# Causal grouped-query attention with low-rank keys and values, plus gated feed-forward

A Trainium2 kernel in raw Bass, and a series of changes to it. Each change is traced through the code, then its result is given.

The first phase runs four chunks of 512 rows: it normalises and transposes the input, projects keys and values through a ring of four PSUM banks, and accumulates a gated feed-forward in four more banks. Operands are split into a high half, copied by ScalarE, and a low half, subtracted by VectorE or GpSimd, and TensorE multiplies two split operands in the three `PASSES`. The second phase walks 128 query-block units in the order of `PRODUCTS`, with `S` for scores, `T` for transposes, `PV` for values, `W` for the output product and `Q` for query projection. ScalarE, VectorE and GpSimd follow the lists in `ORDERS`, which a small timing model computes while the kernel is being built. All order between engines comes from counting semaphores such as `w_hi`, `w_split`, `q_done`, `q_split` and `oT_hi`.

## The inputs

The reference program's inputs, by name, type and shape:

~~~text
L0_attn_hidden_states: float32 [2, 1024, 512]
L0_attn_Wq: float32 [4096, 512]
L0_attn_Wkr: float32 [512, 512]
L0_attn_Wdk: float32 [512, 512]
L0_attn_Wupk: float32 [512, 512]
L0_attn_Wupv: float32 [1024, 512]
L0_attn_Wo: float32 [512, 4096]
L0_ffn_W_gate: float16 [1792, 512]
L0_ffn_W_up: float16 [1792, 512]
L0_ffn_W_down: float16 [512, 1792]
~~~

## The kernel

This version passes the check below. Parts that the changes do not touch are left out, as marked.

~~~python
import itertools
from contextlib import ExitStack
import concourse.bass as bass
from concourse import mybir
F32 = mybir.dt.float32
F32R = mybir.dt.float32r
F16 = mybir.dt.float16
BF16 = mybir.dt.bfloat16
ACT = mybir.ActivationFunctionType
ALU = mybir.AluOpType
AX = mybir.AxisListType
HI, LO = 0, 1
PASSES = ((HI, HI), (HI, LO), (LO, HI))
P = 128
B, S, D = 2, 1024, 512
HEADS, KVH, DH = 32, 8, 128
GRP = HEADS // KVH
HALF = DH // 2
RH = 32
KC = D // P
C = 512
CC = C // P
M = 1792
MB = M // P
TB = S // P
CHUNK = 512
CT = CHUNK // P
CHUNKS = B * S // CHUNK
FFW = 3 * C
EPS = 1e-5
MASKED = -1e30
RING = 4
G_XT = 0
G_CT = G_XT + KC
G_KR = G_CT + CC
G_KN = G_KR + KVH // 2
G_V = G_KN + KVH // 2
GROUPS = G_V + 2 * CT
STORED = range(G_KR, GROUPS)
TURNS = KVH // 2
SPLITS = GROUPS - TURNS
def split_no(n):
    return n + 1 if n < G_KR else n + 1 - TURNS
def stores_upto(slot, n):
    return sum(4 if m < G_V else 1 for m in STORED if m % RING == slot and m <= n)
UNITS = B * KVH * TB
BATCH = KVH * TB
EARLY = 2
AHEAD = 4
SPLIT_BLOCKS = 8
KB = 1024
SHORT = 6 * P
def unit_kv(n):
    return n // TB
ORDER = (3, 2, 1, 0, 4, 6, 5, 7)
def unit_block(n):
    return ORDER[n % TB]
def key_blocks(n):
    return unit_block(n) + 1
def first_key_block(n):
    return sum(key_blocks(m) for m in range(n))
def query_of(n, j):
    return n // AHEAD * AHEAD + j
def score_parts(W):
    return 1 if W <= 512 else 2
PLACES = (("S", 0, 0.0), ("W", 0, 0.15), ("S", 1, 0.2), ("S", 2, 0.3), ("S", 3, 0.7), ("Q", 0, 1.0))
LAG = 3
OPENING = [("Q", 0, 0), ("Q", 1, 0), ("Q", 2, 0), ("S", 0, 0), ("Q", 3, 0), ("S", 0, 1), ("Q", 4, 0),
           ("S", 0, 2), ("Q", 5, 0), ("S", 0, 3)]
def product_order(units):
    out = []
    for k in range(units + 2):
        blocks = key_blocks(k - 1) if 1 <= k <= units else 0
        tiles = []
        for j in range(blocks + LAG):
            tiles += [("T", k - 1, j)] * (j < blocks)
            tiles += [("PV", k - 1, j - LAG)] * (LAG <= j)
        tiles = tiles[:2 * blocks]
        first_pv = min(LAG, blocks)
        step = [(i + 0.5, 1, e) for i, e in enumerate(tiles)]
        for order, (kind, j, place) in enumerate(PLACES):
            n = k + {"S": 0, "Q": AHEAD, "W": -2}[kind]
            if kind == "Q" and k < EARLY:
                continue
            if 0 <= n < units:
                at = place * len(tiles) if k >= EARLY else 0.0
                if kind == "W":
                    at = min(at, first_pv + 0.4)
                step.append((at, 2 if at >= len(tiles) else 0, order, (kind, n, j)))
        step = [e[-1] for e in sorted(step, key=lambda e: (e[0], e[1], e[2] if len(e) > 3 else 0))]
        if k == 0:
            step = OPENING
        out += step
    return out
PRODUCTS = product_order(UNITS)
def is_last(kind, n, j):
    return kind == "PV" and j == key_blocks(n) - 1
URGENT = {"T": 0, "PV": 0, "W": 0, "NORM": 0, "INV": 1, "QL": 1, "EXP": 2, "S": 2, "Q": 3}
def followers(kind, n, j):
    cols = key_blocks(n) * P / 1000
    if kind == "S":
        return [("dve", "S", n, j, 1.04 * cols + 0.08, 0.1), ("act", "EXP", n, j, 0.98 * cols + 0.15, 0.2),
                ("dve", "INV", n, j, 0.12, 0.06), ("pool", "NORM", n, j, 1.83 * cols + 0.03, 0.05)]
    if kind == "Q":
        return [("dve", "Q", n, j, 1.97, 0.05), ("pool", "Q", n, j, 1.1, 0.1),
                ("act", "QL", n, j, 0.55, 0.1), ("pool", "QL", n, j, 1.1, 0.1)]
    if kind == "W":
        return [("dve", "W", n, j, 0.61, 0.1)]
    if kind == "T" or is_last(kind, n, j):
        return [("act", kind, n, j, 0.53, 0.08), ("dve", kind, n, j, 0.61, 0.1)]
    return []
def product_needs(kind, n, j, tiles):
    if kind == "Q":
        return [("dve", "Q", n - 1, 0)] if n >= AHEAD else []
    if kind == "W":
        return [("dve", "PV", n, key_blocks(n) - 1)]
    if kind == "S":
        head = n * GRP + j - 2
        return [("pool", "QL", query_of(n, j), 0)] + ([("dve", "S", head // GRP, head % GRP)] if head >= 0 else [])
    if kind == "T":
        return [("pool", "NORM", n, GRP - 1)] + [("dve", "T", *t) for t in tiles[-2:-1]]
    return [("dve", "T", n, j)] + ([("dve", "W", n - 1, 0)] if j == 0 and n else [])
def product_cost(kind, n, j):
    if kind == "S":
        return max(3 * key_blocks(n) * P * 0.00045, 0.33)
    return {"Q": 2.72, "T": 0.44, "PV": 0.72, "W": 2.72}[kind]
def orders():
    engines = ("act", "dve", "pool")
    ready = {e: [] for e in engines}
    busy = dict.fromkeys(engines, False)
    done, taken, tiles = {}, {e: [] for e in engines}, []
    pe_free, at, calendar, serial = 0.0, 0, [(0.0, 0, "pe", None)], itertools.count(1)
    def note(t, what, item):
        heapq_push(calendar, (t, next(serial), what, item))
    while calendar:
        now, _, what, item = calendar.pop(0)
        if what == "ready":
            ready[item[0][0]].append((URGENT[item[0][1]], now, next(serial), item))
        elif what == "free":
            busy[item] = False
        elif what == "done":
            done[item[0][:4]] = now
            if item[1:]:
                note(now + 0.08, "ready", item[1:])
        while at < len(PRODUCTS) and pe_free <= now + 1e-9:
            event = PRODUCTS[at]
            needs = product_needs(*event, tiles)
            if any(d not in done for d in needs):
                break
            begin = max([pe_free] + [done[d] + 0.1 for d in needs])
            if begin > now + 1e-9:
                note(begin, "pe", None)
                break
            at += 1
            if event[0] == "T":
                tiles.append(event[1:])
            pe_free = begin + product_cost(*event)
            note(pe_free, "pe", None)
            chain = followers(*event)
            if chain:
                note(pe_free + 0.2, "ready", chain)
        for e in engines:
            if ready[e] and not busy[e]:
                chain = min(ready[e])[-1]
                ready[e].remove(min(ready[e]))
                busy[e] = True
                taken[e].append(chain[0][1:4])
                note(now + chain[0][4], "free", e)
                note(now + chain[0][4] + chain[0][5], "done", chain)
    return taken
def heapq_push(calendar, entry):
    calendar.append(entry)
    calendar.sort(key=lambda x: x[:2])
ORDERS = orders()
def wait(engine, signal, count):
    if count > 0:
        engine.wait_ge(signal, count)
def program(nc, a, scr, out):
    with ExitStack() as ctx:
        edge = -(-nc.sbuf_base // 64) * 64
        def sb(name, offset, shape, dt=F32):
            return nc.alloc_sbuf_tensor_at(name, shape, dt, offset=edge + offset)
        def sem(name):
            return ctx.enter_context(nc.semaphore(name))
# ... lines 185 to 203 left out
        hT = sb("hT", 73 * KB, [P, 2, 2, 512], F32R)
        pT = sb("pT", 3 * KB, [P, 4, 2, 512], F32R)
        oT = sb("oT", 19 * KB, [P, 2, 512], F32R)
        prob = [sb("short_prob", 23 * KB, [P, GRP, SHORT]), sb("long_prob", 35 * KB, [P, GRP, S])]
        acc = sb("acc", 51 * KB, [P, TB, D])
        late_qT = sb("late_qT", 67 * KB, [P, GRP, 2, 512], F32R)
        wkr = sb("wkr", 83 * KB, [P, 2, KC, 512], F32R)
        x_in = sb("x_in", 99 * KB, [P, CT, D])
        xn = sb("xn", 107 * KB, [P, CT, D])
        wdk = sb("wdk", 115 * KB, [P, 2, KC, C], F32R)
        wupk = sb("wupk", 131 * KB, [P, 2, CC, 512], F32R)
        cT = sb("cT", 147 * KB, [P, 2, CC, CHUNK], F32R)
        wupv = sb("wupv", 163 * KB, [P, 2, 2, CC, 512], F32R)
# ... lines 217 to 232 left out
        with ExitStack() as banks:
            ring = [banks.enter_context(nc.psum_tensor(f"ring{i}", [P, 512], F32)) for i in range(RING)]
            down = [banks.enter_context(nc.psum_tensor(f"down{i}", [P, 512], F32)) for i in range(CT)]
        with ExitStack() as banks:
            qb, ob, ptb0, ptb1 = (banks.enter_context(nc.psum_tensor(x, [P, 512], F32))
                                  for x in ("qb", "ob", "ptb0", "ptb1"))
            scores = [banks.enter_context(nc.psum_tensor(f"scores{i}", [P, 1024], F32)) for i in range(2)]
# ... lines 240 to 313 left out
        GE = B * KVH
        def load_wq(sp, m):
            ge, h = m // TB, m % GRP
            if m >= 2:
                sp.wait_ge(q_done, m - 1 if m >= AHEAD + 2 else m - AHEAD + 1)
            sp.dma_start(wq[:, m % 2].bitcast(F32).rearrange("p x k d -> p (x k d)"),
                         scr["w"][ge % KVH * 4 + h // 2, :, h % 2].rearrange("p x d -> p (x d)"))\
                .then_inc(wq_loaded[m % 2], 16)
        def load_k(sp, ge):
            if ge >= 2:
# ... lines 324 to 345 left out
        def load_queries_x(sp, b, x):
            if b:
                sp.wait_ge(q_done, b * BATCH - TB + x * AHEAD + AHEAD)
            sp.dma_start(x2T[:, x].bitcast(F32).rearrange("p a k s -> p (a k s)"),
                         scr["xT"][b * 2 + x].rearrange("p a k s -> p (a k s)")).then_inc(x_ready[x], 16)
        def load_acc(sp, b, i):
            sp.dma_start(acc[:, i], scr["ffn"][b * TB + i]).then_inc(acc_ready[i], 16)
        def store_out(sp, b, n):
            sp.wait_ge(acc_done, (b + 1) * BATCH - TB + n + 1)
            sp.dma_start(out[b, :, unit_block(n)], acc[:, unit_block(n)]).then_inc(out_stored, 16)
        def query_bank(n):
            if n < AHEAD + EARLY:
                return first_qb[n % AHEAD]
            return qb
        def turning(n):
            if 0 < n < AHEAD:
                return prob[1][:, n, 0:512], prob[1][:, n, 512:1024]
            return q_cos[:], q_sin[:]
        def early_x(sp):
            sp.wait_ge(emptied, (CHUNKS - 1) * GROUPS + G_KN)
            sp.wait_ge(xT_stored, 16 * 2)
            load_queries_x(sp, 0, 0)
        def early_keys(sp):
            sp.wait_ge(emptied, (CHUNKS - 1) * GROUPS + G_KR)
            for s in range(RING):
                sp.wait_ge(stored[s], 16 * stores_upto(s, GROUPS) * 2)
            load_k(sp, 0)
            sp.dma_start(qtab[:], a["qtab"]).then_inc(tab2, 16)
        def early_rest(sp, m):
# ... lines 375 to 384 left out
            elif m in (5, 6):
                sp.dma_start(x2T[:, 1, m - 5].bitcast(F32).rearrange("p k s -> p (k s)"),
                             scr["xT"][1, :, m - 5].rearrange("p k s -> p (k s)")).then_inc(opening_loaded, 16)
            elif m == MB - 1:
                for h in range(2):
                    sp.dma_start(opening_wq[:, h].bitcast(F32).rearrange("p x k d -> p (x k d)"),
                                 scr["w"][1, :, h].rearrange("p x d -> p (x d)")).then_inc(opening_loaded, 16)
                load_wo_b(sp, 0)
        def begin_heads(sp):
            for x in range(2):
                sp.wait_ge(wq_loaded[x], 16)
            sp.wait_ge(opening_loaded, 64)
            for x in range(2):
                sp.sem_inc(wq_loaded[x], 16)
# ... lines 399 to 405 left out
            load_v(sp, 1)
            sp.wait_ge(q_done, AHEAD)
            load_k(sp, 1)
        def keys_sync(sp):
            def load_x(c):
                wait(sp, xn_ready, c * CT)
                sp.dma_start(x_in[:], a["x"][c]).then_inc(x_loaded, 16)
            def load_tab(c):
                wait(sp, emptied, (c - 1) * GROUPS + G_KN)
                sp.dma_start(ktab[:], a["ktab"][c]).then_inc(tab_loaded, 16)
            def load_ff(c, m, o):
                wait(sp, down_cast, c * MB + m - 1)
                sp.dma_start(ff_raw[:, o], a["ffw"][m]).then_inc(ff_loaded[o], 16)
            def fetch_w(c, u):
                wait(sp, w_kept_lo, c * SPLIT_BLOCKS + u - 1)
                sp.dma_start(w_raw2[:, u % 2 * 2:u % 2 * 2 + 2], a["wqo"][c * SPLIT_BLOCKS + u])\
                    .then_inc(w_fetched[u % 2], 16)
# ... lines 423 to 427 left out
            def chunk(c, last=False):
                wait(sp, emptied, c * GROUPS + G_CT)
                sp.dma_start(scr["xT"][c].rearrange("p a k s -> p (a k s)"),
                             xT[:].bitcast(F32).rearrange("p a k s -> p (a k s)")).then_inc(xT_stored, 16)
                load_ff(c, 0, 0)
                load_ff(c, 1, 1)
                if last:
                    early_keys(sp)
                else:
                    load_x(c + 1)
                for n in STORED:
                    s = n % RING
                    if n == G_KN:
                        early_x(sp) if last else load_tab(c + 1)
                    if n == G_V + 6:
                        load_ff(c, 2, 0)
                    if n < G_KN:
                        wait(sp, k_split, c * TURNS + n - G_KR + 1)
                    else:
                        wait(sp, emptied, c * GROUPS + n + 1)
                    if n < G_V:
                        for q in range(4):
                            if n < G_KN:
                                head, row = 2 * (n - G_KR) + q % 2, q // 2 * HALF
                            else:
                                head, row = 2 * (n - G_KN) + q // 2, q % 2 * HALF + RH
                            sp.dma_start(scr["k"][head, row:row + RH, c], stage[q * RH:(q + 1) * RH, s].bitcast(F32))\
                                .then_inc(stored[s], 16)
                    else:
                        t, v = (n - G_V) // 2, (n - G_V) % 2
                        sp.dma_start(scr["v"][v, :, :, c * CT + t], stage[:, s].bitcast(F32)).then_inc(stored[s], 16)
                wait(sp, w_split, len(pieces))
                wait(sp, wk_split, len(key_pieces))
                wait(sp, ff_stored, c * 16)
                sp.dma_start(ff_out[:], a["x"][c]).then_inc(res_loaded, 16)
                for m in range(2, MB + 1):
                    if 2 < m < MB:
                        load_ff(c, m, m % 2)
                    u = m - 7
                    if 0 <= u:
                        keep_w(c, u)
                    if -2 <= u < SPLIT_BLOCKS - 2:
                        fetch_w(c, u + 2)
                    if last:
                        early_rest(sp, m)
# ... lines 473 to 489 left out
        def keys_gpsimd(pool):
            nc.gpsimd.memset(power[:], -0.5).then_inc(ident_ready, 1)
            nc.gpsimd.memset(ident[:], 0.0).then_inc(ident_ready, 1)
            wait(pool, ident_ready, 2)
# ... lines 494 to 496 left out
            def rstd_of(c):
                for h in range(2):
                    wait(pool, ln_step, c * 4 + 2 * h + 2)
                    nc.gpsimd.tensor_tensor(rstd[:, 2 * h:2 * h + 2], var_eps[:, 2 * h:2 * h + 2],
                                            power[:, 2 * h:2 * h + 2], ALU.pow).then_inc(rstd_ready, 1)
            def turn(c):
                for i in range(TURNS):
                    kc, ks = k_cos[:, i % 2], k_sin[:, i % 2]
                    wait(pool, emptied, c * GROUPS + G_KR + i + 1)
                    nc.gpsimd.tensor_tensor(kc, kc, ks, ALU.add).then_inc(k_turned, 1)
            rstd_of(0)
# ... lines 508 to 511 left out
            for n, (_, src, hi, lo) in enumerate(key_pieces):
                wait(pool, wk_hi, n + 1)
                nc.gpsimd.tensor_tensor(lo, src, hi.bitcast(F32), ALU.subtract).then_inc(wk_split, 1)
            for c in range(CHUNKS):
                turn(c)
                if c + 1 < CHUNKS:
                    rstd_of(c + 1)
        def keys_scalar(act):
            def split_weights(some, done):
                for loaded, src, hi, _ in some:
                    wait(act, w_loaded[loaded], 16)
                    nc.scalar.activation(hi, src, ACT.Copy).then_inc(done, 1)
            def cast_gate_up(c, m, o):
                wait(act, ff_loaded[o], (c * MB + m + (2 - o)) * 8)
# ... lines 526 to 528 left out
            def cast_down(c, m, o):
                wait(act, down_done, c * MB + m - 1)
                nc.scalar.activation(ff_w[:, o, 2 * C:], ff_raw[:, o, 2 * C:], ACT.Copy)\
                    .then_inc(down_cast, 1)
            def gate(c, m, o):
# ... lines 534 to 537 left out
                wait(act, down_done, c * MB + m - 1)
                nc.scalar.activation(hT[:, o, HI], h32[:], ACT.Copy).then_inc(h_hi, 1)
            def keep_hi(c, u2, p):
                wait(act, w_fetched[p], c * (8 * SPLIT_BLOCKS) + u2 * 16 + 16)
                wait(act, w_kept[p], c * (8 * SPLIT_BLOCKS) + u2 * 16)
                for s in (2 * p, 2 * p + 1):
                    wait(act, stored[s], (c + 1) * (16 * stores_upto(s, GROUPS)))
                nc.scalar.activation(stage[:, 2 * p:2 * p + 2, HI], w_raw2[:, 2 * p:2 * p + 2], ACT.Copy)\
                    .then_inc(w_kept_hi, 1)
            def chunk(c):
                for n in range(G_XT, GROUPS):
                    if c == 0:
                        if n < G_CT:
                            split_weights(pieces[n:n + 1], w_hi)
                        elif n in (G_CT, G_CT + 1):
                            split_weights(key_pieces[n - G_CT:n - G_CT + 1], wk_hi)
                        elif n in (G_KR, G_KR + 1):
                            split_weights(pieces[KC + n - G_KR:KC + n - G_KR + 1], w_hi)
                    if n == G_CT + 2 and c:
                        store_ff(c - 1)
                    if n == G_V:
                        cast_gate_up(c, 0, 0)
                    if n == G_V + 2:
                        cast_gate_up(c, 1, 1)
                    if n == G_V + 4:
                        cast_down(c, 0, 0)
                    if n >= G_KR:
                        s = n % RING
                        if n < G_KR + RING:
                            wait(act, w_kept[s // 2], c * (8 * SPLIT_BLOCKS))
                        wait(act, stored[s], c * (16 * stores_upto(s, GROUPS)) + 16 * stores_upto(s, n - 1))
                    if G_KR <= n < G_KN:
                        wait(act, k_turned, c * TURNS + n - G_KR + 1)
                        nc.scalar.activation(stage[:, s, HI], k_cos[:, (n - G_KR) % 2], ACT.Copy).then_inc(k_hi, 1)
                        continue
                    wait(act, group_done, c * GROUPS + n + 1)
                    if n < G_CT:
                        if n == 0:
                            wait(act, xT_stored, c * 16)
                        dst = xT[:, HI, n - G_XT]
                    elif n < G_KR:
                        dst = cT[:, HI, n - G_CT]
                    else:
                        dst = stage[:, s, HI]
                    nc.scalar.activation(dst, ring[n % RING][:], ACT.Copy).then_inc(hi_ready, 1)
                for m2 in range(0, 2):
                    for o in range(2):
                        gate(c, m2 * 2 + o, o)
                        cast_gate_up(c, m2 * 2 + (o + 2), o)
                        cast_down(c, m2 * 2 + (o + 1), 1 - o)
                for u2 in range(0, SPLIT_BLOCKS // 2):
                    for o in range(2):
                        gate(c, u2 * 2 + (o + 4), o)
                        cast_gate_up(c, u2 * 2 + (o + 6), o)
                        cast_down(c, u2 * 2 + (o + 5), 1 - o)
                        keep_hi(c, u2, o)
                gate(c, MB - 2, 0)
                cast_down(c, MB - 1, 1)
                gate(c, MB - 1, 1)
            def store_ff(c):
                wait(act, ff_copied, c * CT + CT)
                act.dma_start(scr["ffn"][c * CT:c * CT + CT].rearrange("t p d -> p t d"), ff_out[:])\
                    .then_inc(ff_stored, 16)
# ... lines 601 to 603 left out
        def keys_vector(dve):
            def split_weights(ns):
                for n in ns:
                    _, src, hi, lo = pieces[n]
                    wait(dve, w_hi, n + 1)
                    nc.vector.tensor_tensor(lo, src, hi.bitcast(F32), ALU.subtract).then_inc(w_split, 1)
            def split_lo(c, n, hi, lo):
                wait(dve, hi_ready, c * SPLITS + split_no(n))
                nc.vector.tensor_tensor(lo, ring[n % RING][:], hi.bitcast(F32), ALU.subtract)\
                    .then_inc(emptied, 1)
            def hidden(c, m, o):
                wait(dve, up_done, c * MB + m + 1)
                wait(dve, silu_ready, c * MB + m + 1)
                wait(dve, h_split, c * MB + m)
                nc.vector.tensor_tensor(h32[:], ring[2 + o][:], silu[:], ALU.mult).then_inc(h_ready, 1)
                wait(dve, h_hi, c * MB + m + 1)
                nc.vector.tensor_tensor(hT[:, o, LO], h32[:], hT[:, o, HI].bitcast(F32), ALU.subtract)\
                    .then_inc(h_split, 1)
            def norm_stats(c, t):
                nc.vector.bn_stats(stats[:, t], x_in[:, t])
# ... lines 624 to 631 left out
            def normalise(c, h):
                wait(dve, rstd_ready, c * 2 + h + 1)
                for t in (2 * h, 2 * h + 1):
                    nc.vector.tensor_scalar(xn[:, t], x_in[:, t], mv[:, t, 0:1], rstd[:, t:t + 1],
                                            ALU.subtract, ALU.mult).then_inc(xn_ready, 1)
            def first_norm():
                for h in range(2):
# ... lines 639 to 644 left out
            def next_norm(c, n):
# ... lines 646 to 651 left out
                else:
                    if n == CT + 2:
                        wait(dve, group_done, c * GROUPS - GROUPS + G_CT)
                    normalise(c, n - CT - 2)
            def projections(c):
                for n in range(G_XT, GROUPS):
                    if c == 0 and n in (G_KR, G_KR + 1):
                        split_weights((KC + n - G_KR,))
                    elif c and n == G_CT:
                        finish_ffn(c - 1)
                    if G_KR <= n < G_KN:
                        turn_keys(c, n - G_KR)
                        if n > G_KR:
                            keys_lo(c, n - G_KR - 1)
                        continue
                    dst = xT[:, :, n - G_XT] if n < G_CT else cT[:, :, n - G_CT] if n < G_KR else stage[:, n % RING]
                    split_lo(c, n, dst[:, HI], dst[:, LO])
                    if c == 0 and n < G_CT:
                        split_weights((n - G_XT,))
                    if n == G_KN:
                        keys_lo(c, TURNS - 1)
                    if n >= G_V and c + 1 < CHUNKS:
                        next_norm(c + 1, n - G_V)
            def turn_keys(c, i):
                bank, kc, ks = ring[(G_KR + i) % RING], k_cos[:, i % 2], k_sin[:, i % 2]
                if i == 0:
                    wait(dve, tab_loaded, c * 16 + 16)
                wait(dve, group_done, c * GROUPS + G_KR + i + 1)
                wait(dve, k_split, c * TURNS + i - 1)
                nc.vector.tensor_tensor(ks[0:HALF], bank[HALF:P], ktab[HALF:P, 1], ALU.mult)
                nc.vector.tensor_tensor(ks[HALF:P], bank[0:HALF], ktab[0:HALF, 1], ALU.mult)
                nc.vector.tensor_tensor(kc, bank[:], ktab[:, 0], ALU.mult).then_inc(emptied, 1)
            def keys_lo(c, i):
                s = (G_KR + i) % RING
                wait(dve, k_hi, c * TURNS + i + 1)
                nc.vector.tensor_tensor(stage[:, s, LO], k_cos[:, i % 2], stage[:, s, HI].bitcast(F32),
                                        ALU.subtract).then_inc(k_split, 1)
            def keep_lo(c, m, p):
                wait(dve, w_kept_hi, c * SPLIT_BLOCKS + m + 1)
# ... lines 691 to 703 left out
            def finish_ffn(c):
                wait(dve, down_done, c * MB + MB)
                wait(dve, res_loaded, c * 16 + 16)
                for t in range(CT):
                    nc.vector.tensor_tensor(ff_out[:, t], down[t][:], ff_out[:, t], ALU.add)\
                        .then_inc(ff_copied, 1)
# ... lines 710 to 714 left out
        def keys_tensor(pe):
            def products(n, c, pairs, out=None):
                wait(pe, emptied, c * GROUPS + n + 1 - RING)
                for i, (l, r) in enumerate(pairs):
                    mm = nc.tensor.matmul(ring[n % RING][:], l, r, start=(i == 0), stop=(i == len(pairs) - 1))
                mm.then_inc(group_done, 1)
            def transposes(n, c, blocks):
                wait(pe, emptied, c * GROUPS + n + 1 - RING)
                for i, src in enumerate(blocks):
                    mm = nc.tensor.transpose(ring[n % RING][:, i * P:(i + 1) * P], src, ident[:])
                mm.then_inc(group_done, 1)
            def gate_up(c, m, o, first=False):
                wait(pe, gate_up_cast, c * MB + m + 1)
                wait(pe, h_ready, c * MB + m - 1)
                for side, done in ((0, gate_done), (1, up_done)):
# ... lines 730 to 732 left out
                    for i in range(2 * KC):
                        mm = nc.tensor.matmul(ring[2 * side + o][:], w[:, (i // 2) * P:(i // 2 + 1) * P],
                                              xT[:, i % 2, i // 2], start=(i == 0), stop=(i == 2 * KC - 1))
                    mm.then_inc(done, 1)
            def project_down(c, m, o, first=False, last=False):
                wait(pe, down_cast, c * MB + m + 1)
                wait(pe, h_split, c * MB + m + 1)
                for t in range(CT):
                    for part in (HI, LO):
                        mm = nc.tensor.matmul(down[t][:], hT[:, o, part, t * P:(t + 1) * P],
                                              ff_w[:, o, 2 * C:3 * C],
                                              start=(first and part == HI), stop=(last and part == LO))
                mm.then_inc(down_done, 1)
            wait(pe, ident_ready, 3)
            for c in range(CHUNKS):
# ... lines 748 to 752 left out
                else:
                    for t in range(CT):
                        wait(pe, xn_ready, t + 1)
                        for k in range(KC):
                            mm = nc.tensor.transpose(ring[k][:, t * P:(t + 1) * P], xn[:, t, k * P:(k + 1) * P], ident[:])
                            if t == CT - 1:
                                mm.then_inc(group_done, 1)
                for m in range(CC):
                    wait(pe, emptied, c * GROUPS + G_CT + m + 1 - RING)
                    for k in range(KC):
                        if m == 0:
                            wait(pe, emptied, c * GROUPS + G_XT + k + 1)
                            wait(pe, w_split, k + 1)
                        for i, (w, x) in enumerate(PASSES):
                            mm = nc.tensor.matmul(ring[(G_CT + m) % RING][:], wdk[:, w, k, m * P:(m + 1) * P],
                                                  xT[:, x, k], start=(k == 0 and i == 0),
                                                  stop=(k == KC - 1 and i == len(PASSES) - 1))
                    mm.then_inc(group_done, 1)
                wait(pe, wk_split, 1)
                for q in range(KVH // 2):
                    products(G_KR + q, c, [(wkr[:, w, k, q * P:(q + 1) * P], xT[:, x, k])
                                            for k in range(KC) for w, x in PASSES])
                wait(pe, emptied, c * GROUPS + G_KR)
                wait(pe, wk_split, 2)
                for q in range(KVH // 2):
                    products(G_KN + q, c, [(wupk[:, w, k, q * P:(q + 1) * P], cT[:, x, k])
                                            for k in range(CC) for w, x in PASSES])
                wait(pe, w_split, len(pieces))
                for t in range(CT):
                    for v in range(2):
# ... lines 783 to 821 left out
        def heads_gpsimd(pool):
            for kind, n, h in ORDERS["pool"]:
# ... lines 824 to 829 left out
                elif kind == "Q":
                    pool.wait_ge(q_read, n + 1)
                    qc, qs = turning(n)
                    nc.gpsimd.tensor_tensor(qc, qc, qs, ALU.add).then_inc(q_turned, 1)
                elif kind == "QL":
                    pool.wait_ge(q_hi, n + 1)
                    q = qT[n // AHEAD % 2][:, n % GRP]
                    nc.gpsimd.tensor_tensor(q[:, LO], turning(n)[0], q[:, HI].bitcast(F32), ALU.subtract)\
                        .then_inc(q_split, 1)
        def heads_scalar(act):
            for kind, n, j in ORDERS["act"]:
                if kind == "EXP":
                    hd, W = n * GRP + j, key_blocks(n) * P
                    act.wait_ge(max_ready, hd + 1)
                    if hd > 7:
                        act.wait_ge(inv_ready, hd - 7)
                    nc.scalar.activation(prob[n % 2][:, j, 0:W], prob[n % 2][:, j, 0:W], ACT.Exp,
                                         bias=nmax[:, hd % 8:hd % 8 + 1], scale=-1.0,
                                         accum_out=rsum[:, hd % 8:hd % 8 + 1]).then_inc(exp_done, 1)
                elif kind == "QL":
                    act.wait_ge(q_turned, n + 1)
                    nc.scalar.activation(qT[n // AHEAD % 2][:, n % GRP, HI], turning(n)[0], ACT.Copy)\
                        .then_inc(q_hi, 1)
                elif kind == "T":
                    t = first_key_block(n) + j
                    if t == 0:
                        act.wait_ge(ff_stored, 16 * CHUNKS)
                        act.wait_ge(w_kept_lo, SPLIT_BLOCKS * CHUNKS)
                        for p in range(2):
                            act.wait_ge(w_kept[p], 8 * SPLIT_BLOCKS * CHUNKS)
                    act.wait_ge(t_done, t + 1)
                    nc.scalar.activation(pT[:, t % 4, HI], ptb[t % 2][:], ACT.Copy).then_inc(pT_hi, 1)
                elif is_last(kind, n, j):
                    act.wait_ge(o_done, n + 1)
                    nc.scalar.activation(oT[:, HI], ob[:], ACT.Copy).then_inc(oT_hi, 1)
        def heads_vector(dve):
            dve.wait_ge(tab2, 16)
            dve.wait_ge(const, 2)
            for kind, n, j in ORDERS["dve"]:
                if kind == "S":
                    hd, W = n * GRP + j, key_blocks(n) * P
                    if hd == 0:
                        for p in range(2):
                            dve.wait_ge(w_kept[p], 8 * SPLIT_BLOCKS * CHUNKS)
                        for x in range(RING):
                            dve.wait_ge(stored[x], 16 * stores_upto(x, GROUPS) * CHUNKS)
                        dve.wait_ge(xT_stored, 16 * CHUNKS)
                    dve.wait_ge(s_done, hd + 1)
                    if hd > 7:
                        dve.wait_ge(exp_done, hd - 7)
                    nc.vector.memset(seen[:, hd % 8:hd % 8 + 1], 0.0)
                    parts = score_parts(W)
                    nc.vector.tensor_tensor_reduce(
                        prob[n % 2][:, j, 0:W].rearrange("p (a c) -> p a c", a=parts),
                        scores[hd % 2][:, 0:parts * 512].rearrange("p (a c) -> p a c", a=parts)[:, :, 0:W // parts],
                        mask[:, S - W:].rearrange("p (a c) -> p a c", a=parts), -1.0, 3e38, ALU.add, ALU.min,
                        nmax[:, hd % 8:hd % 8 + 1]).then_inc(max_ready, 1)
                elif kind == "Q":
                    x = n // AHEAD % 2 * CHUNK
                    cos, sin = (qtab[:, i, x:x + CHUNK] for i in range(2))
                    dve.wait_ge(q_done, n + 1)
                    if n >= AHEAD:
                        dve.wait_ge(q_split, 1 if n == AHEAD else n)
                    elif n == 1:
                        dve.wait_ge(xT_stored, 16 * CHUNKS)
                    bank = query_bank(n)
                    qc, qs = turning(n)
                    nc.vector.tensor_tensor(qs[0:HALF], bank[HALF:P], sin[HALF:P], ALU.mult)
                    nc.vector.tensor_tensor(qs[HALF:P], bank[0:HALF], sin[0:HALF], ALU.mult)
                    nc.vector.tensor_tensor(qc, bank[:], cos, ALU.mult).then_inc(q_read, 1)
                elif kind == "T":
                    t = first_key_block(n) + j
                    dve.wait_ge(pT_hi, t + 1)
                    nc.vector.tensor_tensor(pT[:, t % 4, LO], ptb[t % 2][:], pT[:, t % 4, HI].bitcast(F32),
                                            ALU.subtract).then_inc(pT_split, 1)
                elif is_last(kind, n, j):
                    dve.wait_ge(oT_hi, n + 1)
                    nc.vector.tensor_tensor(oT[:, LO], ob[:], oT[:, HI].bitcast(F32), ALU.subtract)\
                        .then_inc(o_split, 1)
                elif kind == "W":
                    i_b = unit_block(n)
                    if n % BATCH < TB:
                        dve.wait_ge(acc_ready[i_b], (n // BATCH + 1) * 16)
                    dve.wait_ge(w_done, n + 1)
                    nc.vector.tensor_tensor(acc[:, i_b], ob[:], acc[:, i_b], ALU.add)\
                        .then_inc(acc_done, 1)
                elif kind == "INV":
                    hd = n * GRP + j
                    dve.wait_ge(exp_done, hd + 1)
                    if hd > 7:
                        dve.wait_ge(normed, hd - 7)
                    nc.vector.reciprocal(rinv[:, hd % 8:hd % 8 + 1], rsum[:, hd % 8:hd % 8 + 1])\
                        .then_inc(inv_ready, 1)
        def heads_tensor(pe):
            for kind, n, j in PRODUCTS:
                e, i = unit_kv(n), unit_block(n)
                if kind == "Q":
                    x = n // AHEAD % 2
                    if n % BATCH in (0, AHEAD):
                        pe.wait_ge(x_ready[x], (n // BATCH + 1) * 16)
                    w_q = wq[:, n % 2]
                    if n in (2, 3):
                        w_q = opening_wq[:, n - 2]
                        pe.wait_ge(opening_loaded, 64)
                    else:
                        pe.wait_ge(wq_loaded[n % 2], n // 2 * 16 + 16)
                    if n >= AHEAD:
                        pe.wait_ge(q_read, n if n >= AHEAD + EARLY else n - AHEAD + 1)
                    bank = query_bank(n)
                    for k in range(KC):
                        for m, (w, p) in enumerate(PASSES):
                            mm = nc.tensor.matmul(bank[:], w_q[:, w, k], x2T[:, x, p, k],
                                                  start=(k == 0 and m == 0),
                                                  stop=(k == KC - 1 and m == len(PASSES) - 1))
                    mm.then_inc(q_done, 1)
                elif kind == "S":
                    hd, W = n * GRP + j, key_blocks(n) * P
                    if j == 0 and n % TB == 0:
                        pe.wait_ge(k_loaded[e % 2], e // 2 * 32 + 32)
                    if n % AHEAD == 0:
                        pe.wait_ge(q_split, query_of(n, j) + 1)
                    if hd == 0:
                        pe.wait_ge(ff_copied, CHUNKS * CT)
# ... lines 953 to 957 left out
                    for x, y in PASSES:
                        for c in range(parts):
                            mm = nc.tensor.matmul(sc[:, c * 512:c * 512 + cols],
                                                  q[:, x, i % AHEAD * P:i % AHEAD * P + P],
                                                  kT[e % 2][:, y, c * cols:(c + 1) * cols],
                                                  start=(x == HI and y == HI), stop=(x == LO))
                    mm.then_inc(s_done, 1)
                elif kind == "T":
                    t = first_key_block(n) + j
# ... lines 967 to 970 left out
                    for h in range(GRP):
                        mm = nc.tensor.transpose(ptb[t % 2][:, h * P:(h + 1) * P],
                                                 prob[n % 2][:, h, j * P:(j + 1) * P], ident[:])
                    mm.then_inc(t_done, 1)
                elif kind == "PV":
                    t = first_key_block(n) + j
                    if t == 0:
                        pe.wait_ge(q_read, AHEAD + EARLY)
                    if j == 0:
                        if n:
# ... lines 981 to 988 left out
                    if is_last(kind, n, j):
                        mm.then_inc(o_done, 1)
                elif kind == "W":
                    pe.wait_ge(o_split, n + 1)
                    heads = (2, 3, 0, 1) if n % TB == TB - 1 else (0, 1, 2, 3)
                    for h in heads:
                        if n % TB == 0 and h == 0:
                            pe.wait_ge(wo_a_loaded[e % 2], e // 2 * 16 + 16)
                        if n % TB == 0 and h == 2:
                            pe.wait_ge(wo_b_loaded, (e + 1) * 16)
                        w = wo_a[:, e % 2, h] if h < 2 else wo_b[:, h - 2]
                        for m, (x, y) in enumerate(PASSES):
                            mm = nc.tensor.matmul(ob[:], oT[:, x, h * P:(h + 1) * P], w[:, y],
                                                  start=(h == heads[0] and m == 0),
                                                  stop=(h == heads[-1] and m == len(PASSES) - 1))
                        if n % TB == TB - 1 and h == 3:
                            mm.then_inc(wo_b_used, 1)
                    mm.then_inc(w_done, 1)
        block = ctx.enter_context(nc.Block())
        @block.sync
        def _(sp):
            keys_sync(sp)
            heads_sync(sp)
        @block.gpsimd
        def _(pool):
            keys_gpsimd(pool)
            heads_gpsimd(pool)
        @block.scalar
        def _(act):
            keys_scalar(act)
            heads_scalar(act)
        @block.vector
        def _(dve):
            keys_vector(dve)
            heads_vector(dve)
        @block.tensor
        def _(pe):
            keys_tensor(pe)
            heads_tensor(pe)
def build(nc, a, out):
    scr = {
        "xT": nc.dram_tensor("xT_parts", [CHUNKS, P, 2, KC, CHUNK], F32, kind="Internal").ap(),
        "w": nc.dram_tensor("w_parts", [4 * KVH, P, 2, 2, 512], F32, kind="Internal").ap(),
        "k": nc.dram_tensor("k_parts", [KVH, P, CHUNKS, 2, CHUNK], F32, kind="Internal").ap(),
        "v": nc.dram_tensor("v_parts", [2, P, 2, B * TB, 4 * DH], F32, kind="Internal").ap(),
        "ffn": nc.dram_tensor("ffn_out", [B * TB, P, D], F32, kind="Internal").ap(),
    }
    program(nc, a, scr, out)
def kernel(L0_attn_hidden_states, L0_attn_Wq, L0_attn_Wkr, L0_attn_Wdk, L0_attn_Wupk, L0_attn_Wupv,
# ... lines 1038 to 1044 left out
    def by_partition(wt, cols):
        k, n = wt.shape
        return wt.reshape(k // P, P, n // cols, cols).transpose(2, 1, 0, 3)
# ... lines 1048 to 1056 left out
    arrays = {
# ... lines 1058 to 1064 left out
        "ktab": np.tile(np.stack([np.concatenate([cosK] * 4), np.concatenate([sinK, sinK, -sinK, -sinK])], 1)
# ... lines 1066 to 1070 left out
    a = {k: nc.dram_tensor(f"in_{k}", v.shape, mybir.dt.from_np(v.dtype), kind="ExternalInput").ap()
         for k, v in arrays.items()}
    out = nc.dram_tensor("out", [B, P, TB, D], F32, kind="ExternalOutput").ap()
# ... lines 1074 to 1077 left out
~~~

## The check

Each version is built for the chip and then run in the instruction-level simulator with its race detector on. The run must end, and the outputs must be finite and agree with the reference within bounds. A version can fail by a data race (a PSUM bank conflict among them), a semaphore race, a deadlock, NaN or inf, wrong values, a read of memory that it has not written, or a refusal by the build. The simulator fills memory that was never written with NaN and refuses most reads of bytes that still belong to an earlier tile.

## Change 1, to the kernel above

~~~diff
--- before.py
+++ after.py
@@ -666,8 +666,8 @@
                         continue
                     dst = xT[:, :, n - G_XT] if n < G_CT else cT[:, :, n - G_CT] if n < G_KR else stage[:, n % RING]
                     split_lo(c, n, dst[:, HI], dst[:, LO])
-                    if c == 0 and n < G_CT:
-                        split_weights((n - G_XT,))
+                    if c == 0 and n in (G_XT + 1, G_XT + 2):
+                        split_weights((n - G_XT + 1,))
                     if n == G_KN:
                         keys_lo(c, TURNS - 1)
                     if n >= G_V and c + 1 < CHUNKS:
~~~

In the first chunk, `projections` now calls `split_weights` after groups `G_XT + 1` and `G_XT + 2`, for pieces 2 and 3, in place of a call after every `xT` group. Two things are to be checked: whether each `w_hi` count that `split_weights` awaits arrives without needing a later vector instruction, and whether every low half in `pieces` is written and `w_split` reaches each count that `keys_tensor` awaits.

ScalarE runs `split_weights(pieces[n:n + 1], w_hi)` at the head of groups 0 to 3, before each group's wait on `group_done`. VectorE awaits `w_hi` 3 after `split_lo` of group 1 and `w_hi` 4 after group 2. ScalarE raises them at the heads of groups 2 and 3, behind transposes that wait for `ident_ready` and `xn_ready`. No later vector instruction is needed for these two counts, so the first place holds for them.

The vector calls of chunk 0 are now pieces 2 and 3, then 4 and 5 at groups 8 and 9. Pieces 0 and 1 have no call. `w_split` counts calls, so piece 2 raises it to 1. That meets `wait(pe, w_split, k + 1)` at `k` = 0, and the `(LO, HI)` pass then reads `wdk[:, LO, 0]`, which nothing has written.

A second fault stands behind it. At `k` = 2 the wait needs 3, yet the third increment sits at group 8, after `split_lo` of group 4, which needs this same unfinished sum. The unwritten read comes two blocks earlier and is met first.

Verdict: it reads memory that it has not written, or goes out of bounds.

Result: the version read memory that it had not written, or went out of bounds.

~~~text
RuntimeError: Attempt to read data for sbuf tensor wdk_78 (id: 35) accessed memory that's uninitialized
~~~

## Change 2, to the kernel above

~~~diff
--- before.py
+++ after.py
@@ -655,8 +655,8 @@
                     normalise(c, n - CT - 2)
             def projections(c):
                 for n in range(G_XT, GROUPS):
-                    if c == 0 and n in (G_KR, G_KR + 1):
-                        split_weights((KC + n - G_KR,))
+                    if c == 0 and n == G_XT:
+                        split_weights((0, 1))
                     elif c and n == G_CT:
                         finish_ffn(c - 1)
                     if G_KR <= n < G_KN:
~~~

In the first chunk, `projections` now calls `split_weights((0, 1))` at `G_XT`, in place of the calls for pieces `KC` and `KC + 1` at `G_KR` and `G_KR + 1`. Two things are to be checked: whether the low halves of `wupv` are written before the value products read them, and whether each `w_split` count awaited in `keys_tensor` implies that the matching `wdk` low half is complete.

The untouched test `if c == 0 and n < G_CT` still splits pieces 0 to 3 after groups 0 to 3. With the new call the vector order is 0, 1, 0, 1, 2, 3, and pieces `KC` and `KC + 1` have no call. Six increments satisfy `wait(pe, w_split, len(pieces))`, so the value products would read low halves of `wupv` that were never written. Those products come after sixteen other groups.

For `wdk`, count 3, awaited at `k` = 2, is raised by the second split of piece 0, so a count no longer names its block. Trouble starts sooner. At group 0 VectorE writes the low half of block 0, splits piece 1, runs `split_lo`, and writes block 0's low half again. Its waits in between, on `w_hi` and `hi_ready`, are raised by ScalarE, which does not wait on `w_split` before raising them. The newest vector work behind them is `normalise`, through `xn_ready`.

The Trainium skill's VectorE page says that the drain between vector instructions is no visibility fence. The two writes to `wdk` therefore race. Both store equal bits, so this pair alone would not harm a chip.

Verdict: it fails with a data race.

Result: the version failed with a data race.

~~~text
RaceCondition: Single-core race (core 0)
WRITE(wdk_78) without proper synchronization with prior op WRITE(wdk_78) which is DVE instruction #15, but this WRITE is only synchronized with DVE instructions through #14.
Prior Instruction I-6968 : DVE TensorTensor wait:S[w_hi]>=1 out=[dt.float32r@wdk_78_set+2048:[[4096, 128], [1, 512]]] in=[dt.float32@first_raw_85_set:[[2048, 128], [1, 512]], dt.float32@wdk_78_set:[[4096, 128], [1, 512]]] op=AluOpType.subtract  update:S[w_split]++1
Current Instruction I-6974 : DVE TensorTensor wait:S[w_hi]>=1 out=[dt.float32r@wdk_78_set+2048:[[4096, 128], [1, 512]]] in=[dt.float32@first_raw_85_set:[[2048, 128], [1, 512]], dt.float32@wdk_78_set:[[4096, 128], [1, 512]]] op=AluOpType.subtract  update:S[w_split]++1
~~~

## Change 3, to the kernel above

This one passes the check and is taken as given; a later change starts from it.

~~~diff
--- before.py
+++ after.py
@@ -87,6 +87,8 @@
                 if kind == "W":
                     at = min(at, first_pv + 0.4)
                 step.append((at, 2 if at >= len(tiles) else 0, order, (kind, n, j)))
+                if kind == "Q" and blocks == 2:
+                    step.append((len(tiles) - 0.6, 0, order, ("QF", n, j)))
         step = [e[-1] for e in sorted(step, key=lambda e: (e[0], e[1], e[2] if len(e) > 3 else 0))]
         if k == 0:
             step = OPENING
@@ -110,7 +112,7 @@
         return [("act", kind, n, j, 0.53, 0.08), ("dve", kind, n, j, 0.61, 0.1)]
     return []
 def product_needs(kind, n, j, tiles):
-    if kind == "Q":
+    if kind in ("QF", "Q"):
         return [("dve", "Q", n - 1, 0)] if n >= AHEAD else []
     if kind == "W":
         return [("dve", "PV", n, key_blocks(n) - 1)]
@@ -120,10 +122,16 @@
     if kind == "T":
         return [("pool", "NORM", n, GRP - 1)] + [("dve", "T", *t) for t in tiles[-2:-1]]
     return [("dve", "T", n, j)] + ([("dve", "W", n - 1, 0)] if j == 0 and n else [])
+def q_part(kind, n):
+    divided = n >= AHEAD + EARLY and key_blocks(n - AHEAD - 1) == 2
+    return (0, KC // 2) if kind == "QF" else (KC // 2 if divided else 0, KC)
 def product_cost(kind, n, j):
     if kind == "S":
         return max(3 * key_blocks(n) * P * 0.00045, 0.33)
-    return {"Q": 2.72, "T": 0.44, "PV": 0.72, "W": 2.72}[kind]
+    if kind in ("QF", "Q"):
+        part = q_part(kind, n)
+        return (part[1] - part[0]) * 0.68
+    return {"T": 0.44, "PV": 0.72, "W": 2.72}[kind]
 def orders():
     engines = ("act", "dve", "pool")
     ready = {e: [] for e in engines}
@@ -941,7 +949,8 @@
                             mm = nc.tensor.matmul(bank[:], w_q[:, w, k], x2T[:, x, p, k],
                                                   start=(k == 0 and m == 0),
                                                   stop=(k == KC - 1 and m == len(PASSES) - 1))
-                    mm.then_inc(q_done, 1)
+                    if kind == "Q":
+                        mm.then_inc(q_done, 1)
                 elif kind == "S":
                     hd, W = n * GRP + j, key_blocks(n) * P
                     if j == 0 and n % TB == 0:
~~~

## Change 4, to the kernel above

~~~diff
--- before.py
+++ after.py
@@ -84,8 +84,10 @@
                 continue
             if 0 <= n < units:
                 at = place * len(tiles) if k >= EARLY else 0.0
+                if kind == "S" and k >= UNITS - AHEAD:
+                    at *= 0.7
                 if kind == "W":
-                    at = min(at, first_pv + 0.4)
+                    at = min(at, first_pv + 0.4) if k < units else 0.0
                 step.append((at, 2 if at >= len(tiles) else 0, order, (kind, n, j)))
         step = [e[-1] for e in sorted(step, key=lambda e: (e[0], e[1], e[2] if len(e) > 3 else 0))]
         if k == 0:
@@ -353,6 +355,8 @@
         def store_out(sp, b, n):
             sp.wait_ge(acc_done, (b + 1) * BATCH - TB + n + 1)
             sp.dma_start(out[b, :, unit_block(n)], acc[:, unit_block(n)]).then_inc(out_stored, 16)
+        def out_parts(n):
+            return (slice(0, 512),) if n < UNITS - 1 else (slice(256, 512), slice(0, 256))
         def query_bank(n):
             if n < AHEAD + EARLY:
                 return first_qb[n % AHEAD]
@@ -861,7 +865,8 @@
                     nc.scalar.activation(pT[:, t % 4, HI], ptb[t % 2][:], ACT.Copy).then_inc(pT_hi, 1)
                 elif is_last(kind, n, j):
                     act.wait_ge(o_done, n + 1)
-                    nc.scalar.activation(oT[:, HI], ob[:], ACT.Copy).then_inc(oT_hi, 1)
+                    for c in out_parts(n):
+                        nc.scalar.activation(oT[:, HI, c], ob[:, c], ACT.Copy).then_inc(oT_hi, 1)
         def heads_vector(dve):
             dve.wait_ge(tab2, 16)
             dve.wait_ge(const, 2)
@@ -903,9 +908,10 @@
                     nc.vector.tensor_tensor(pT[:, t % 4, LO], ptb[t % 2][:], pT[:, t % 4, HI].bitcast(F32),
                                             ALU.subtract).then_inc(pT_split, 1)
                 elif is_last(kind, n, j):
-                    dve.wait_ge(oT_hi, n + 1)
-                    nc.vector.tensor_tensor(oT[:, LO], ob[:], oT[:, HI].bitcast(F32), ALU.subtract)\
-                        .then_inc(o_split, 1)
+                    for x, c in enumerate(out_parts(n)):
+                        dve.wait_ge(oT_hi, n + 1 + x)
+                        nc.vector.tensor_tensor(oT[:, LO, c], ob[:, c], oT[:, HI, c].bitcast(F32), ALU.subtract)\
+                            .then_inc(o_split, 1)
                 elif kind == "W":
                     i_b = unit_block(n)
                     if n % BATCH < TB:
@@ -992,6 +998,8 @@
                     pe.wait_ge(o_split, n + 1)
                     heads = (2, 3, 0, 1) if n % TB == TB - 1 else (0, 1, 2, 3)
                     for h in heads:
+                        if n == UNITS - 1 and h == 0:
+                            pe.wait_ge(o_split, n + 2)
                         if n % TB == 0 and h == 0:
                             pe.wait_ge(wo_a_loaded[e % 2], e // 2 * 16 + 16)
                         if n % TB == 0 and h == 2:
~~~

The change moves late `S` and `W` products earlier and splits the last unit's `oT` copy and subtraction into two column slices, with a second `o_split` wait before head 0. Two things are to be checked: whether the `oT_hi` and `o_split` counts cover the `oT` columns each head reads, and whether both slices of `ob` are read before the last `W` matmuls write `ob`.

Units 0 to 126 add one each to `oT_hi` and `o_split`. Unit 127 adds two: 128 for columns 256 to 511 and 129 for columns 0 to 255. VectorE awaits `n + 1 + x`, which is 128 and then 129. As 127 % 8 is 7, the heads run `(2, 3, 0, 1)`: heads 2 and 3 read the upper columns after `o_split` 128, heads 0 and 1 the lower ones after 129. The counts cover the columns.

`ob` is `[P, 512]` in F32, 2048 bytes, one PSUM bank. Once its first copy raises `oT_hi` to 128, ScalarE starts the second, reading `ob[:, 0:256]`, with no wait on VectorE. The same count releases VectorE's first subtract, which reads `ob[:, 256:512]`. The Trainium skill's PSUM page forbids two engines in one bank and quadrant at once, even for reads of disjoint columns, so these two collide.

A second fault follows. `W` starts at `o_split` 128, and head 2 writes all 512 columns while the second subtract still has to read 0 to 255. It needs the first subtract finished, so the bank conflict is met first.

Verdict: it fails with a data race.

Result: the version failed with a data race.

~~~text
PsumBankConflict: PSUM bank conflict (core 0): DVE READ(ob) and the earlier Activation READ(ob) both use PSUM bank 1, partitions 0-31, and nothing orders them: the earlier instruction is Activation instruction #1709 and engine DVE is only synchronized with Activation instructions through #1708. Two engines may not access one 2048-byte PSUM bank within the same 32-partition quadrant at the same time, reads included and whether or not their bytes overlap (here partitions 0-127 on Activation and 0-127 on DVE): the bank is one single-ported RAM per partition and the hardware does not arbitrate. On trn2 the NEFF runs to completion and NRT reports TRAINIUM_NC_ERROR_TYPE_PSUM_COLLISION (NRT_EXEC_COMPLETED_WITH_ERR, code 1004), a colliding read can return corrupted data and a colliding Activation or DVE write is mostly dropped; measured for every pairing of a PE write, an Activation read or write and a DVE read or write in one block, clean across quadrants and across banks. Order the two with a semaphore wait, or put them on different banks. (neuron-cc's scheduler fences such pairs, in a pass concourse does not run; Tile serializes the accesses to each PSUM bank.)
[cut]
~~~

## Change 5, to the kernel above

~~~diff
--- before.py
+++ after.py
@@ -66,7 +66,7 @@
 PLACES = (("S", 0, 0.0), ("W", 0, 0.15), ("S", 1, 0.2), ("S", 2, 0.3), ("S", 3, 0.7), ("Q", 0, 1.0))
 LAG = 3
 OPENING = [("Q", 0, 0), ("Q", 1, 0), ("Q", 2, 0), ("S", 0, 0), ("Q", 3, 0), ("S", 0, 1), ("Q", 4, 0),
-           ("S", 0, 2), ("Q", 5, 0), ("S", 0, 3)]
+           ("S", 0, 2), ("S", 0, 3), ("Q", 5, 0)]
 def product_order(units):
     out = []
     for k in range(units + 2):
@@ -96,6 +96,8 @@
 def is_last(kind, n, j):
     return kind == "PV" and j == key_blocks(n) - 1
 URGENT = {"T": 0, "PV": 0, "W": 0, "NORM": 0, "INV": 1, "QL": 1, "EXP": 2, "S": 2, "Q": 3}
+def rank(kind, n):
+    return -1 if kind in ("Q", "QL") and n < AHEAD else URGENT[kind]
 def followers(kind, n, j):
     cols = key_blocks(n) * P / 1000
     if kind == "S":
@@ -207,6 +209,7 @@
         prob = [sb("short_prob", 23 * KB, [P, GRP, SHORT]), sb("long_prob", 35 * KB, [P, GRP, S])]
         acc = sb("acc", 51 * KB, [P, TB, D])
         late_qT = sb("late_qT", 67 * KB, [P, GRP, 2, 512], F32R)
+        spare_turn = sb("spare_turn", 79 * KB, [P, 2, 512])
         wkr = sb("wkr", 83 * KB, [P, 2, KC, 512], F32R)
         x_in = sb("x_in", 99 * KB, [P, CT, D])
         xn = sb("xn", 107 * KB, [P, CT, D])
@@ -360,6 +363,8 @@
         def turning(n):
             if 0 < n < AHEAD:
                 return prob[1][:, n, 0:512], prob[1][:, n, 512:1024]
+            if n == AHEAD + 1:
+                return spare_turn[:, 0], spare_turn[:, 1]
             return q_cos[:], q_sin[:]
         def early_x(sp):
             sp.wait_ge(emptied, (CHUNKS - 1) * GROUPS + G_KN)
@@ -547,12 +552,14 @@
             def chunk(c):
                 for n in range(G_XT, GROUPS):
                     if c == 0:
-                        if n < G_CT:
-                            split_weights(pieces[n:n + 1], w_hi)
+                        if n == G_XT:
+                            split_weights(pieces[0:3], w_hi)
+                        elif n == G_XT + 2:
+                            split_weights(pieces[3:4], w_hi)
                         elif n in (G_CT, G_CT + 1):
                             split_weights(key_pieces[n - G_CT:n - G_CT + 1], wk_hi)
-                        elif n in (G_KR, G_KR + 1):
-                            split_weights(pieces[KC + n - G_KR:KC + n - G_KR + 1], w_hi)
+                        elif n == G_KR:
+                            split_weights(pieces[KC:], w_hi)
                     if n == G_CT + 2 and c:
                         store_ff(c - 1)
                     if n == G_V:
@@ -655,19 +662,21 @@
                     normalise(c, n - CT - 2)
             def projections(c):
                 for n in range(G_XT, GROUPS):
-                    if c == 0 and n in (G_KR, G_KR + 1):
-                        split_weights((KC + n - G_KR,))
+                    if c == 0 and n == G_XT:
+                        split_weights((0, 1))
                     elif c and n == G_CT:
                         finish_ffn(c - 1)
                     if G_KR <= n < G_KN:
                         turn_keys(c, n - G_KR)
+                        if c == 0 and n in (G_KR, G_KR + 2):
+                            split_weights((KC + (n - G_KR) // 2,))
                         if n > G_KR:
                             keys_lo(c, n - G_KR - 1)
                         continue
                     dst = xT[:, :, n - G_XT] if n < G_CT else cT[:, :, n - G_CT] if n < G_KR else stage[:, n % RING]
                     split_lo(c, n, dst[:, HI], dst[:, LO])
-                    if c == 0 and n < G_CT:
-                        split_weights((n - G_XT,))
+                    if c == 0 and n in (G_XT + 1, G_XT + 2):
+                        split_weights((n - G_XT + 1,))
                     if n == G_KN:
                         keys_lo(c, TURNS - 1)
                     if n >= G_V and c + 1 < CHUNKS:
@@ -837,6 +846,7 @@
                     nc.gpsimd.tensor_tensor(q[:, LO], turning(n)[0], q[:, HI].bitcast(F32), ALU.subtract)\
                         .then_inc(q_split, 1)
         def heads_scalar(act):
+            nc.scalar.activation(rsum[:, 0:1], power[:, 0:1], ACT.Exp)
             for kind, n, j in ORDERS["act"]:
                 if kind == "EXP":
                     hd, W = n * GRP + j, key_blocks(n) * P
@@ -888,8 +898,10 @@
                     x = n // AHEAD % 2 * CHUNK
                     cos, sin = (qtab[:, i, x:x + CHUNK] for i in range(2))
                     dve.wait_ge(q_done, n + 1)
-                    if n >= AHEAD:
-                        dve.wait_ge(q_split, 1 if n == AHEAD else n)
+                    if n >= AHEAD + EARLY:
+                        dve.wait_ge(q_split, n)
+                    elif n == AHEAD:
+                        dve.wait_ge(q_split, 1)
                     elif n == 1:
                         dve.wait_ge(xT_stored, 16 * CHUNKS)
                     bank = query_bank(n)
~~~

The change reorders `OPENING` and the weight splits, gives query unit `AHEAD + 1` the buffer `spare_turn` without a `q_split` wait, adds an early `Exp`, and defines `rank`. Two things are to be checked: whether every use of `spare_turn` is ordered against the accesses to `hT` and `late_qT` at the same addresses, and whether the `w_hi` and `w_split` counts match the pieces in their new order.

`spare_turn` spans 79 to 83 KB. Its first half lies on `hT[:, 1, LO]`, and the whole of it lies on `late_qT[:, 3]`. VectorE writes it for unit 5 after `q_done` 6, raised by a matmul behind all of `keys_tensor`. The Trainium skill's TensorE page says that matmuls complete in program order, so `project_down` has read `hT` by then. `late_qT[:, 3]` is first written by ScalarE for unit 7, after `q_turned` 8. That needs `q_read` 8, and VectorE's unit 7 first awaits `q_split` 7, which includes the last read of `spare_turn`. Unit 6 awaits `q_split` 6, so `q_cos` is free of unit 4. Every use is ordered. The early `Exp` reads `power` after `group_done` counts that stand behind `wait(pe, ident_ready, 3)`. Head 0 rewrites `rsum[:, 0:1]` after `max_ready` 1, which needs `q_hi` 1 and so the `Exp` in front of it. `("S", 0, 3)`, now ahead of `("Q", 5, 0)`, waits for `q_split` 4, which units 0 to 3 supply.

ScalarE raises `w_hi` for pieces 0 to 2 at group 0, 3 at group 2, and 4 and 5 at group 8, each ahead of that group's waits. VectorE splits 0 and 1 before group 0, 2 after group 1, 3 after group 2, 4 in group 8 and 5 in group 10. The order ascends, so `w_split` `k + 1` means block `k` is complete, and six increments reach `len(pieces)`.

Verdict: it passes the check.

Result: the version passed the check.

## Change 6, on top of change 5

~~~diff
--- before.py
+++ after.py
@@ -137,7 +137,7 @@
     while calendar:
         now, _, what, item = calendar.pop(0)
         if what == "ready":
-            ready[item[0][0]].append((URGENT[item[0][1]], now, next(serial), item))
+            ready[item[0][0]].append((rank(*item[0][1:3]), now, next(serial), item))
         elif what == "free":
             busy[item] = False
         elif what == "done":
@@ -662,8 +662,8 @@
                     normalise(c, n - CT - 2)
             def projections(c):
                 for n in range(G_XT, GROUPS):
-                    if c == 0 and n == G_XT:
-                        split_weights((0, 1))
+                    if c == 0 and n in (G_KR, G_KR + 1):
+                        split_weights((KC + n - G_KR,))
                     elif c and n == G_CT:
                         finish_ffn(c - 1)
                     if G_KR <= n < G_KN:
~~~

The change makes `orders` sort ready work by `rank`, and replaces the `split_weights((0, 1))` call at `G_XT` with calls for pieces `KC` and `KC + 1` at `G_KR` and `G_KR + 1`. Two things are to be checked: whether the new `ORDERS` lists fit the semaphore waits, and whether `w_split` reaches each count that the `wdk` matmuls await with the matching low half written.

`rank` returns -1 for `Q` and `QL` items of units below `AHEAD`, and only `orders` uses it. An item still enters a ready list only after its product or the previous item of its chain. `ORDERS` is consumed by the `heads_*` functions, and each engine's block runs its `keys_*` function first. Nothing in chunk 0 of the first phase depends on those lists, so the second place decides.

There the vector calls are now piece 2 after group 1, piece 3 after group 2, piece 4 twice in group 8, and piece 5 in groups 9 and 10. Six calls are made, none for pieces 0 or 1. ScalarE raises `w_hi` to 3 at group 0, so piece 2 proceeds and takes `w_split` to 1. TensorE's `wait(pe, w_split, k + 1)` passes at `k` = 0, and the `(LO, HI)` pass reads `wdk[:, LO, 0]`, which was never written.

Another fault waits at `k` = 2. It needs count 3, raised only at group 8, behind `split_lo` of group 4, whose sum is this one. The unwritten read at `k` = 0 comes first.

Verdict: it reads memory that it has not written, or goes out of bounds.

Result: the version read memory that it had not written, or went out of bounds.

~~~text
RuntimeError: Attempt to read data for sbuf tensor wdk_79 (id: 36) accessed memory that's uninitialized
~~~

## Change 7, on top of change 3

~~~diff
--- before.py
+++ after.py
@@ -931,20 +931,21 @@
         def heads_tensor(pe):
             for kind, n, j in PRODUCTS:
                 e, i = unit_kv(n), unit_block(n)
-                if kind == "Q":
+                if kind in ("QF", "Q"):
                     x = n // AHEAD % 2
-                    if n % BATCH in (0, AHEAD):
-                        pe.wait_ge(x_ready[x], (n // BATCH + 1) * 16)
-                    w_q = wq[:, n % 2]
-                    if n in (2, 3):
-                        w_q = opening_wq[:, n - 2]
-                        pe.wait_ge(opening_loaded, 64)
-                    else:
-                        pe.wait_ge(wq_loaded[n % 2], n // 2 * 16 + 16)
-                    if n >= AHEAD:
-                        pe.wait_ge(q_read, n if n >= AHEAD + EARLY else n - AHEAD + 1)
+                    part = q_part(kind, n)
+                    w_q = opening_wq[:, n - 2] if n in (2, 3) else wq[:, n % 2]
+                    if part[0] == 0:
+                        if n % BATCH in (0, AHEAD):
+                            pe.wait_ge(x_ready[x], (n // BATCH + 1) * 16)
+                        if n in (2, 3):
+                            pe.wait_ge(opening_loaded, 64)
+                        else:
+                            pe.wait_ge(wq_loaded[n % 2], n // 2 * 16 + 16)
+                        if n >= AHEAD:
+                            pe.wait_ge(q_read, n if n >= AHEAD + EARLY else n - AHEAD + 1)
                     bank = query_bank(n)
-                    for k in range(KC):
+                    for k in range(*part):
                         for m, (w, p) in enumerate(PASSES):
                             mm = nc.tensor.matmul(bank[:], w_q[:, w, k], x2T[:, x, p, k],
                                                   start=(k == 0 and m == 0),
~~~

The change makes `heads_tensor` execute `QF` entries, with `q_part` choosing the `k` range and the waits made only by the part that starts at zero. Two things are to be checked: whether every `Q` whose part starts at `KC // 2` follows a `QF` of the same unit, and whether the partial sum in `qb` stays intact between the two and starts only after `q_read` permits.

`product_order` adds `QF` where `key_blocks(k - 1)` is 2, at steps 3, 11, up to 123, giving `n` = 7, 15, up to 127. `q_part` tests `key_blocks(n - AHEAD - 1)`, the same block count, so it divides exactly these 16 units. With four tiles, `QF` sorts at 3.4, the last `PV` at 3.5 and `Q` at 4.0. Each divided `Q` thus follows its own `QF`, and ranges (0, 2) and (2, 4) cover all `KC` blocks.

`QF` issues the `start=True` matmul into `qb`. Only that one `PV` stands between the parts, and its sum is in `ob`, another bank. `q_done` is raised by the `Q` part alone, so VectorE's wait for `n + 1` never admits a half sum.

`QF` has `part[0] == 0` and makes `pe.wait_ge(q_read, n)`, so unit `n - 1` has been read out of `qb` first. `product_needs` holds `QF` for `("dve", "Q", n - 1, 0)`, so in `ORDERS` that item precedes the followers of the `PV` behind `QF`. The wait closes no circle.

Verdict: it passes the check.

Result: the version passed the check.

## Change 8, on top of change 7

~~~diff
--- before.py
+++ after.py
@@ -87,8 +87,6 @@
                 if kind == "W":
                     at = min(at, first_pv + 0.4)
                 step.append((at, 2 if at >= len(tiles) else 0, order, (kind, n, j)))
-                if kind == "Q" and blocks == 2:
-                    step.append((len(tiles) - 0.6, 0, order, ("QF", n, j)))
         step = [e[-1] for e in sorted(step, key=lambda e: (e[0], e[1], e[2] if len(e) > 3 else 0))]
         if k == 0:
             step = OPENING
~~~

The change removes the `QF` entries from `product_order` and leaves `q_part` and the part-based `Q` branch of `heads_tensor` as they are. Two things are to be checked: whether the sum of every query unit in `qb` covers all `KC` blocks and begins with a `start=True` matmul, and whether the `x_ready`, `wq_loaded` and `q_read` waits are made before each unit's matmuls.

`q_part` decides from block counts and never looks at `PRODUCTS`. For unit 7, `key_blocks(2)` is 2, so `divided` is true and the part of `("Q", 7, 0)` is (2, 4). The loop runs `k` = 2 and 3 only, and `start=(k == 0 and m == 0)` is never true. The sum lacks two of the four blocks and adds onto what unit 6 left in `qb`. The same holds for units 15, 23, up to 127.

The waits on `x_ready`, `wq_loaded` and `q_read` all stand under `if part[0] == 0:`. Here `part[0]` is 2, so unit 7 makes none of them. `load_wq` for `m` = 7 refills `wq[:, 1]` once `q_done` is 6 and brings `wq_loaded[1]` to 64. TensorE's last wait on that semaphore was unit 5's, for 5 // 2 * 16 + 16 = 48.

The first matmul of unit 7 therefore reads `wq[:, 1]` with nothing ordering it after the refill, which is a data race. Outputs are compared only after the run, so the race is met before that comparison.

Verdict: it fails with a data race.

Result: the version failed with a data race.

~~~text
RaceCondition: Single-core race (core 0)
READ(wq_93) without proper synchronization with prior op WRITE(wq_93) that updates wq_loaded1 to 64, but this READ only waited on wq_loaded1 >= 48. The prior op is SDMA packets on HWDGE queue of SP (qSPDynamicHW) engines 0,1,2,3,4,5,6,7,8,9,10,11,12,13,14,15 (#330 on engine 0).
Prior Instruction I-664 :  SP DMACopy wait:S[q_done]>=6 out=[dt.float32@wq_93_set+1024:[[2048, 128], [1, 1024]]] in=[dt.float32@w_parts_set+263168:[[2048, 128], [1, 1024]]] queue=qSPDynamicHW mode=Copy oob_is_err=True cce_op=AluOpType.bypass single_packet=False ant_dge_precooked=True  update:S[wq_loaded1]+=16
[cut]
~~~
